# A change to a kernel

A Trainium2 kernel in raw Bass. Each change is traced through the code before it is run; then its result is given, and at the end why.

## The inputs

The reference program's inputs, by name, type and shape:

~~~text
x: float32 [64, 32, 256]
cond_2048: float32 [64, 256]
L0_cond_ada_w: float32 [256, 1536]
L0_cond_ada_b: float32 [1536]
L0_cond_qkv_w: float32 [256, 6144]
L0_cond_qkv_b: float32 [6144]
L0_cond_out_w: float32 [2048, 256]
L0_cond_out_b: float32 [256]
L0_cond_ffn_w1: float32 [256, 1024]
L0_cond_ffn_b1: float32 [1024]
L0_cond_ffn_w2: float32 [1024, 256]
L0_cond_ffn_b2: float32 [256]
L1_cond_W_ih: float32 [256, 768]
L1_cond_W_hh: float32 [256, 768]
L1_cond_b_ih: float32 [768]
L1_cond_b_hh: float32 [768]
L2_cond_rms_weight: float32 [256]
L2_cond_Wk: float32 [256, 256]
L2_cond_Wo: float32 [256, 256]
L2_cond_ln_gamma: float32 [256]
L2_cond_ln_beta: float32 [256]
L3_cond_coupling: float32 [256, 256]
L3_cond_bias: float32 [256]
~~~

## The kernel

This version passes the check below. Parts that the changes do not touch are left out, as marked.

~~~python
import numpy as np
import concourse.bass as bass
from concourse import mybir
F32 = mybir.dt.float32
F32R = mybir.dt.float32r
BF16 = mybir.dt.bfloat16
ACT = mybir.ActivationFunctionType
ALU = mybir.AluOpType
AX = mybir.AxisListType
P = 128
B, T, D = 64, 32, 256
KC = D // P
TOK = B * T
NG = 4
GT = TOK // NG
GB = B // NG
NT = GT // P
BT = P // T
HEADS, DH = 16, 128
NU = 4
HU = HEADS // NU
INNER = HEADS * DH
MLP = 4 * D
MC = MLP // P
NBLK, BLK = 8, T // 8
DT, EPSILON, ALPHA, BETA, CLAMP = 0.01, 0.08, 0.7, 0.8, 20.0
LN_EPS = 1e-6
WARM_GRU, WARM_START = 10, 12
C_ = DT / 2
A_ = EPSILON * C_
SHIFT = ALPHA / BETA
K2 = 1 - A_ * BETA
K3 = 1 - A_ * BETA * K2
K4 = 1 - 2 * A_ * BETA * K3
K5 = 1 - (A_ * BETA / 3) * (1 + 2 * K2 + 2 * K3 + K4)
W1 = (A_ * C_ / 3) * (1 - BETA * (2 * A_ - 2 * A_ ** 2 * BETA + 2 * A_ ** 3 * BETA ** 2))
W2 = (A_ * C_ / 3) * (2 - BETA * (2 * A_ - 2 * A_ ** 2 * BETA))
W3 = (A_ * C_ / 3) * (2 - 2 * A_ * BETA)
W4 = A_ * C_ / 3
Q_IN_Z3, Q_IN_Z4, Q2_IN_Z4 = 1 + 2 * A_ ** 2 * BETA * C_, 1 + 2 * A_ ** 3 * BETA ** 2 * C_, 1 + 2 * A_ ** 2 * BETA * C_
assert np.float32(Q_IN_Z3) == np.float32(Q_IN_Z4) == np.float32(Q2_IN_Z4) == np.float32(1)
VEC = {}
_at = 0
for _name, _n in (("ada_b", 12), ("qkv_b", 48), ("out_b", 2), ("ffn_b1", 8), ("ffn_b2", 2), ("b_ih", 6),
                  ("b_hh", 6), ("rms_w", 2), ("ln_gamma", 2), ("ln_beta", 2), ("l3_bias", 2)):
    VEC[_name] = _at
    _at += _n
NVEC = _at
SHIFT1, SCALE1, GATE1, SHIFT2, SCALE2, GATE2 = range(6)
ADA_FIRST = 4
IDLE_LOAD, IDLE_FIRST = 40, 16
SOFT = ("max", "sub", "sum", "recip", "norm", "tr0", "tr1", "tr2", "tr3")
GATE = ("gate0", "add0", "gate1", "add1")
FIRST_GATES = (0, 1, 2, 4, 3, 5)
LN2_MOD = ("norm", "scale0", "scale1", "shift0", "shift1")
SUMS1 = NG - 2
LAG = 2
GRU_PE = ("r0", "r1", "z0", "hn0", "z1", "hn1")
GRU_DVE = ("pre_r0", "pre_r1", "pre_z0", "r_hn0", "pre_n0", "z_h0", "pre_z1", "zc_n0", "r_hn1", "h0", "pre_n1",
           "z_h1", "zc_n1", "h1")
GRU_ACT = ("r0", "z0", "zc0", "n0", "r1", "zc1", "z1", "n1")
# ... lines 62 to 71 stand in the diff
            "mul0", "att0", "att1", "recip", "awo")
POOL_PE = ("score06", "rms06", "score7", "rms7", "blocks0", "blocks1", "sum")
POOL_ACT = ("copy0", "square0", "copy1", "square1", "ln06", "inv06", "sq06", "square7", "ln7", "inv7", "sq7", "exp", "blocks1")
RK_FIRST = ("V3", "V4", "sq1", "V5", "D1a", "D1b")
LOG_EXP, EXP_TANH = "natural_log_exp_and_others", "exp_and_others"
OLD = NBLK - 1
RK_START = 3
RK_ACT_START = 2 - 5
def at(step, events, name):
    return step * len(events) + events.index(name) + 1
def rk_pool_count(step, name):
    return 1 + at(step, RK_POOL, name) - (1 if step >= 0 else 0)
def build(nc, xT, cond, ada_w, qkv_w, out_w, ffn_w1, ffn_w2, w_ih, w_hh, wk, wo, coup, vecs, out):
    from contextlib import ExitStack
    ctx = ExitStack()
    base = (nc.sbuf_base + 127) // 128 * 128
    end = nc.sbuf_usable_end
    KB = 1024
    def place(name, shape, dtype, offset):
        size = (int(np.prod(shape[1:])) * (2 if dtype == BF16 else 4) + 31) // 32 * 32
        assert offset + size <= end, (name, offset + size, end)
        return nc.alloc_sbuf_tensor_at(name, shape, dtype, offset=offset), offset + size
    def row(at_, *tiles):
        made = []
        for name, shape, dtype in tiles:
            t, at_ = place(name, shape, dtype, at_)
            made.append(t)
        return (*made, at_)
    with ctx:
        x_all, ada, vec, cnd, ones, eps_t, gb, idle, ones_r, perm = row(
            base, ("x_all", [P, KC, TOK], F32), ("ada", [P, 12, B], F32), ("vec", [P, NVEC], F32),
            ("cnd", [P, KC, B], F32), ("ones", [P, P], F32),
            ("eps_t", [P, 8], F32), ("gb", [P, 8], F32), ("idle", [P, P], BF16), ("ones_r", [P, P], F32R))
        W_hi, W_lo, a_w = row(perm, ("W_hi", [P, NU, KC, 3, HU * DH], F32R), ("W_lo", [P, NU, KC, 3, HU * DH], F32R))
        (wo_hi, wo_lo, stage, rs, x_hi0, x_lo0, x_hi1, x_lo1, qk, V, Pr, BD, o_hi, o_lo, mx, sm, a_end) = row(
            a_w, ("wo_hi", [P, HEADS, D], F32R), ("wo_lo", [P, HEADS, D], F32R), ("stage", [P, 3, HU * DH], F32),
            ("rs", [P, GT], F32),
            ("x_hi0", [P, KC, GT], F32R), ("x_lo0", [P, KC, GT], F32R),
            ("x_hi1", [P, KC, GT], F32R), ("x_lo1", [P, KC, GT], F32R),
            ("qk", [P, 2, 2, GT], F32), ("V", [P, NT, HU * DH], F32), ("Pr", [P, NT * HU, T], F32),
            ("BD", [P, NT * HU, P], F32), ("o_hi", [P, 2, GT], F32R), ("o_lo", [P, 2, GT], F32R),
            ("mx", [P, NT * HU], F32), ("sm", [P, NT * HU], F32))
        x_off = a_w + 32 * KB + 6 * KB + 2 * KB
        sq0, xc0, sq1, xc1, x_end = row(x_off, ("sq0", [P, KC, GT], F32), ("xc0", [P, KC, GT], F32),
                                        ("sq1", [P, KC, GT], F32), ("xc1", [P, KC, GT], F32))
        x_hi, x_lo, xc, sq = (x_hi0, x_hi1), (x_lo0, x_lo1), (xc0, xc1), (sq0, sq1)
        q_off = perm + 2 * 48 * KB + 32 * KB + 6 * KB + 4 * KB * 2 + 2 * KB + 8 * KB
        early, early_end = place("early", [P, 3, HU * DH], F32, x_off + 8 * KB)
        assert early_end <= x_end
        ada_sb, _ = place("ada_sb", [P, KC, 6 * D], F32, q_off)
        (f1_raw, f2_raw, f1_hi, f1_lo, g_hi, f2_hi, f2_lo, m_hi0, m_lo0, g_lo, m_hi1, m_lo1, f_w) = row(
            perm, ("f1_raw", [P, KC, MLP], F32), ("f2_raw", [P, MC, D], F32),
            ("f1_hi", [P, KC, MLP], F32R), ("f1_lo", [P, KC, MLP], F32R), ("g_hi", [P, MC, GT], F32R),
            ("f2_hi", [P, MC, D], F32R), ("f2_lo", [P, MC, D], F32R),
            ("m_hi0", [P, KC, GT], F32R), ("m_lo0", [P, KC, GT], F32R), ("g_lo", [P, MC, GT], F32R),
            ("m_hi1", [P, KC, GT], F32R), ("m_lo1", [P, KC, GT], F32R))
        m_hi, m_lo = (m_hi0, m_hi1), (m_lo0, m_lo1)
        assert f_w <= a_w
        (xtb, xtb_end) = row(a_w, ("xtb", [P, KC, T + 1, B], F32))
        (xorig, fc, fsq, frs, gel, ysc, ih_raw, hh, ih_hi, ih_lo, wk_sb, wo_sb, cp, blk, blk_part, f_end) = row(
            xtb_end, ("xorig", [P, KC, TOK], F32), ("fc", [P, KC, GT], F32),
            ("fsq", [P, KC, GT], F32), ("frs", [P, GT], F32), ("gel", [P, 2, GT], F32), ("ysc", [P, KC, GT], F32),
            ("ih_raw", [P, KC, 3 * D], F32), ("hh", [P, KC, 3 * D], F32),
            ("ih_hi", [P, KC, 3 * D], F32R), ("ih_lo", [P, KC, 3 * D], F32R),
            ("wk_sb", [P, KC, D], F32), ("wo_sb", [P, KC, D], F32), ("cp", [P, KC, D], F32),
# ... lines 137 to 148 left out
        (wqr, wo_c, wo_m, s_mx, s_rs, att, awo_sb, blk_old, s_end) = row(
            perm + 80 * KB, ("wqr", [P, KC, P], F32), ("wo_c", [P, KC, D], F32), ("wo_m", [P, KC], F32), ("s_mx", [P, 2, B], F32),
# ... lines 151 to 153 left out
        RKN = ("q", "qraw", "q2", "q3", "q4", "w", "w4", "Z2", "Z3", "Z4", "E1", "U3", "U4", "V3", "V4", "m", "b4", "P", "D0", "D1", "D2", "th0", "th1")
        rk = {}
        off = xtb_end
        for n in RKN:
            rk[n], off = place("rk_" + n, [P, KC, B], F32, off)
        cpc, ident, db, off = row(off, ("cpc", [P, KC, D], F32), ("ident", [P, P], F32), ("db", [P, 8], F32))
        assert off <= xtb_end + 24 * KB
        ps = ctx.enter_context(nc.psum_tensor("ps", [P, 8, 512], F32))
        PJ = (0, 1)
        SB = 2
        OB = (3, 4)
        YB = (5, 6)
        TB = 7
# ... lines 167 to 170 left out
        RK_PSUM = (("t3", 0, 0), ("U2", 0, 1), ("s1", 0, 2), ("s2", 0, 3),
                   ("s3", 0, 2), ("s4", 0, 3), ("qsq", 1, 0), ("V5", 6, 0))
        for n, bank, slot in RK_PSUM:
            rk[n] = ps[:, bank, KC * B * slot:KC * B * (slot + 1)].rearrange("p (c b) -> p c b", b=B)
        RK_BANK = ((SB, OB[0]), (OB[1], YB[0]))
        R_BANK, Z_BANK, N_BANK = (SB, OB[0]), (OB[1], YB[0]), (YB[1], TB)
        BLK_OUT = (TB, SB)
        MEAN_BANK, VAR_BANK = (*PJ, *PJ), (OB[0], TB, *PJ)
# ... lines 179 to 207 left out
        rk_pe, rk_act, rk_dve, rk_pool, rk0, db_done, id_ones, id_done, stored = (sem(n) for n in (
            "rk_pe", "rk_act", "rk_dve", "rk_pool", "rk0", "db_done", "id_ones", "id_done", "stored"))
        rk_th0, rk_first = sem("rk_th0"), sem("rk_first")
# ... lines 211 to 213 left out
        def ada_rows(which, g, c=None):
            lo = 2 * which
            bs = bass.ds(g * GB, GB) if not isinstance(g, int) else slice(g * GB, g * GB + GB)
            if c is not None:
                return ada[:, lo + c, bs].unsqueeze(2).to_broadcast([P, GB, T])
            return ada[:, lo:lo + 2, bs].unsqueeze(3).to_broadcast([P, KC, GB, T])
# ... lines 220 to 230 left out
        def batch_part(tile, c, lo, hi):
            return tile[:, c, 0:GT].rearrange("p (t b) -> p t b", b=B)[:, :, lo:hi]
# ... lines 233 to 244 left out
        def _(sp):
            def flat(tile):
                return tile[:, :, :].rearrange("p a b -> p (a b)")
            first = ADA_FIRST * P
            sp.dma_start(x_all[:, :, 0:GT], xT[:, :, 0:GT]).then_inc(ld_x0, 16)
            sp.dma_start(cnd[:, :, :], cond).then_inc(ld_v, 16)
            sp.dma_start(ada_sb[:, :, 0:first], ada_w[:, :, 0:first]).then_inc(ld_ada, 16)
# ... lines 252 to 254 left out
            sp.dma_start(ada_sb[:, :, first:], ada_w[:, :, first:]).then_inc(ld_ada2, 16)
# ... lines 256 to 258 left out
            for u in range(1, NU + 1):
# ... lines 260 to 268 left out
                sp.dma_start(stage[:, 0:2, :].rearrange("p a b -> p (a b)"),
                             out_w[:, HU * (u - 1) * D:HU * u * D]).then_inc(ld_stage, 16)
# ... lines 271 to 284 left out
            for i, (lo, hi) in enumerate(((0, 8), (8, 16), (16, 24), (24, T - 1))):
                sp.wait_ge(rk_pool, rk_pool_count(hi, "store"))
                sp.dma_start(out[:, :, lo:hi, :], xtb[:, :, lo:hi, :]).then_inc(stored, 16)
# ... lines 288 to 291 left out
        def _(pe):
            start_counts(pe, "pe")
            def three(out_, pairs, first=True, last=True):
                n = 3 * len(pairs)
                i = 0
                for lh, ll, rh, rl in pairs:
                    for lhsT, rhs in ((lh, rh), (ll, rh), (lh, rl)):
                        r = pe.matmul(out_, lhsT, rhs, start=first and i == 0, stop=last and i == n - 1)
                        i += 1
                return r
            def stat(src, s):
                for c in range(KC):
                    r = pe.matmul(ps[:, TB, :], ones[:, :], src[c], start=c == 0, stop=c == KC - 1)
                r.then_inc(s, 1)
            def stat_of_sum(src, s):
                pe.wait_ge(ones_done, 1)
                pe.matmul(ps[:, TB, :], ones_r[:, :], src[:, 1, :], start=True, stop=False)
                pe.matmul(ps[:, TB, :], ones_r[:, :], src[:, 0, :], start=False, stop=True).then_inc(s, 1)
# ... lines 310 to 334 left out
            def proj(n, ng, u, piece):
# ... lines 336 to 354 left out
                else:
                    t, hs = "qk".index(kind), slice(i * DH, i * DH + DH)
                    tiles = [(W_hi[:, u, c, t, hs], W_lo[:, u, c, t, hs], xh[:, c, :], xl[:, c, :]) for c in range(KC)]
                    if n == 0 and p == 0:
                        three(o, tiles[0:1], last=False)
                        pe.wait_ge(x1_lo, 1)
                        r = three(o, tiles[1:], first=False)
# ... lines 362 to 385 left out
            def head_sum(U, u, h, g):
# ... lines 387 to 392 left out
                for c in range(KC):
                    cs = slice(c * P, c * P + P)
                    r = three(ps[:, YB[c], :], [(wo_hi[:, k, cs], wo_lo[:, k, cs], o_hi[:, h % 2, :], o_lo[:, h % 2, :])],
                              first=k == 0, last=k == HEADS - 1)
                r.then_inc(out_done, 1)
            def ada_tiles(lo, hi, home):
                for j in range(lo, hi):
# ... lines 400 to 470 left out
            def down(k):
# ... lines 472 to 482 left out
                for c in range(KC):
                    cs = slice(c * P, c * P + P)
                    r = three(ps[:, ACC[g][c], :], [(f2_hi[:, m, cs], f2_lo[:, m, cs], g_hi[:, m, :], g_lo[:, m, :])],
                              first=m == 0, last=m == MC - 1)
# ... lines 487 to 490 left out
            def norm_sum(u, g, last):
                if last:
# ... lines 493 to 511 left out
            def keep_warm(n, bank=TB):
                for _ in range(n):
                    pe.matmul(ps[:, bank, 0:P], idle[:, :], idle[:, :], start=True, stop=True)
            def input_gates(j, lo, hi):
                for i in range(lo, hi):
# ... lines 517 to 534 left out
            def state_tile(t, part, c, k, bank, twice=True):
                ms = slice((KC * part + c) * P, (KC * part + c) * P + P)
                h_ = ht[:, t % 2, k, :]
                if twice:
# ... lines 539 to 593 left out
                state_tile(t, 0, 1, 1, R_BANK, False).then_inc(gru_pe, 1)
                state_tile(t, 1, 0, 1, Z_BANK).then_inc(gru_pe, 1)
                state_tile(t, 2, 0, 1, N_BANK, False).then_inc(gru_pe, 1)
                state_tile(t, 1, 1, 0, Z_BANK)
                state_tile(t, 1, 1, 1, Z_BANK).then_inc(gru_pe, 1)
                state_tile(t, 2, 1, 0, N_BANK)
                state_tile(t, 2, 1, 1, N_BANK, False).then_inc(gru_pe, 1)
                if t == 0:
                    pe.wait_ge(iw_lo, 1)
                    input_gates(0, 0, 36)
                j, s_ = t // 8, t % 8
                if j < NG - 1:
                    input_gates(j + 1, GI_STEPS[s_ - 1] if s_ else 0, GI_STEPS[s_])
                else:
                    pool_ahead(t)
            pe.wait_ge(h0, 1)
            pe.wait_ge(gel_done, 2 * MC * NG)
            for t in range(T):
                recur(t)
            def keys7_mm():
                pe.wait_ge(blk7, 1)
                for c in range(KC):
                    for k in range(KC):
                        r = pe.matmul(ps[:, SB, c * B:c * B + B], wk_sb[:, k, c * P:c * P + P], blk[:, k, OLD, :],
                                      start=k == 0, stop=k == KC - 1)
                r.then_inc(p_keys, 1)
            def score7():
                pe.wait_ge(p_dve, at(0, POOL_DVE, "copy7"))
                for k in range(KC):
                    r = pe.matmul(ps[:, OB[1], 0:B], wqr[:, k, :], keys[:, k, OLD * B:], start=k == 0, stop=k == KC - 1)
                r.then_inc(p_pe, 1)
            def rms7():
                pe.wait_ge(p_act, at(0, POOL_ACT, "square7"))
                for k in range(KC):
                    r = pe.matmul(ps[:, OB[0], 0:B], ones[:, :], keys2[:, k, OLD * B:], start=k == 0, stop=k == KC - 1)
                r.then_inc(p_pe, 1)
            def blocks_out(c, k):
                r = pe.matmul(ps[:, BLK_OUT[c], :], wo_c[:, k, c * P:c * P + P],
                              blk[:, k, :, :].rearrange("p n b -> p (n b)"), start=k == 0, stop=k == KC - 1)
                if k == KC - 1:
                    r.then_inc(p_pe, 1)
            def weight_sum():
                pe.wait_ge(id_done, 1)
                pe.wait_ge(p_act, at(0, POOL_ACT, "exp"))
                pe.wait_ge(p_dve, at(0, POOL_DVE, "scaled7"))
                for n in range(NBLK):
                    r = pe.matmul(ps[:, OB[0], 0:B], ident[:, :], s_at[:, n, :], start=n == 0, stop=n == NBLK - 1)
                r.then_inc(p_pe, 1)
            def variance(j):
                rows = yt2[:, :, 8 * j:8 * j + 8, :]
                if j in (1, 2):
                    pe.wait_ge(p_pair, j)
                    pe.matmul(ps[:, VAR_BANK[j], :], ones[:, :], rows[:, 0].rearrange("p t b -> p (t b)"), start=True,
                              stop=True).then_inc(p_var, 1)
                    return
                pe.wait_ge(p_sq, j + 1)
                for c in range(KC):
                    r = pe.matmul(ps[:, VAR_BANK[j], :], ones[:, :], rows[:, c].rearrange("p t b -> p (t b)"),
                                  start=c == 0, stop=c == KC - 1)
                r.then_inc(p_var, 1)
            def twice(ap):
                return ap.unsqueeze(1).to_broadcast([P, 2, B])
# ... lines 656 to 668 stand in the diff
                tanh_done(t, k, "b")
# ... lines 670 to 675 stand in the diff
                coupled(k, 1, 0, False, False)
# ... lines 677 to 682 stand in the diff
            rms7()
            blocks_out(0, 1)
            blocks_out(1, 0)
            blocks_out(1, 1)
            pe.wait_ge(rk_th0, KC)
            pe.wait_ge(p_dve, at(0, POOL_DVE, "scaled7"))
            for c in range(KC):
                coupled(1, c, 0, True, False)
                coupled(1, c, 1, False, False)
            weight_sum()
            mean_mm(2)
            mean_mm(3)
            for j in range(4):
                variance(j)
# ... lines 697 to 720 stand in the diff
            def ln_square(g):
                act.wait_ge(ln_dve, 2 * g + 1)
                act.activation(sq[g % 2][:, :, :], xc[g % 2][:, :, :], ACT.Square).then_inc(ln_act, 1)
            def ln_sqrt(g):
                act.wait_ge(ln_pe, 2 * g + 2)
                if g == 1:
                    act.wait_ge(x1_lo, 1)
                if g > 1:
                    act.wait_ge(ln_pool, 3 * (g - 1))
                act.activation(rs[:, :], ps[:, TB if g else OB[1], :], ACT.Sqrt, bias=eps_t[:, 0:1]).then_inc(ln_act, 1)
            def high(g):
                act.wait_ge(ln_pool, 3 * g)
                act.activation(x_hi[g % 2][:, :, :], xc[g % 2][:, :, :], ACT.Copy).then_inc(x1_hi, 1)
            def query(n, u, h):
                act.wait_ge(proj_done, 12 * n + 2 * h + 1)
                if h >= 2 or n:
                    act.wait_ge(scores_done, 4 * n + h - 1)
                else:
                    act.wait_ge(ada_mm, 2)
                act.activation(qk[:, 0, h % 2, :], ps[:, PJ[0], :], ACT.Identity,
                               bias=col("qkv_b", HU * u + h)).then_inc(act_evac, 1)
            def value(n, i):
                act.wait_ge(proj_done, 12 * n + 8 + i + 1)
                if n:
                    act.wait_ge(pv_done, 1 + 4 * n)
                act.activation(V[:, i, :], ps[:, PJ[0], :], ACT.Copy).then_inc(act_evac, 1)
            def exp(U):
                act.wait_ge(soft, len(SOFT) * U + 2)
                act.activation(Pr[:, :, :], Pr[:, :, :], ACT.Exp, scale=DH ** -0.5).then_inc(exp_done, 1)
            def out_high(U, u, h):
                act.wait_ge(pv_done, 1 + 4 * U + h + 1)
                act.wait_ge(out_done, 1 + 4 * U + max(h - 1, 0))
                act.activation(o_hi[:, h % 2, :], ps[:, OB[h % 2], :], ACT.Identity,
                               bias=col("qkv_b", 2 * HEADS + HU * u + h)).then_inc(ohi_done, 1)
            act.preload_act_table(ACT.Sqrt)
            act.wait_ge(consts, 1)
            for c in range(KC):
                act.wait_ge(*((ln_dve, 1) if c else (cen0, 1)))
                act.activation(sq[0][:, c, :], xc[0][:, c, :], ACT.Square).then_inc(ln_act if c else sqr0, 1)
            ln_sqrt(0)
            for c in range(KC):
                act.wait_ge(mod0, 3 + 3 * c)
                act.activation(x_hi[0][:, c, :], xc[0][:, c, :], ACT.Copy).then_inc(hi0, 1)
            act.preload_act_table(ACT.Exp)
            for h in range(HU):
                query(0, 0, h)
            value(0, 0)
            exp(0)
            value(0, 2)
            def l2_square(g):
                act.wait_ge(l2_dve, 2 * g + 1)
                act.activation((fsq if g else sq[0])[:, :, :], (fc if g else xc[0])[:, :, :], ACT.Square).then_inc(l2_act, 1)
            def l2_sqrt(g):
                act.wait_ge(l2_pe, 2 * g + 2)
                if g > 1:
                    act.wait_ge(l2_mod, at(g - 2, LN2_MOD, "norm"))
                act.activation((frs if g else rs)[:, :], ps[:, TB, :], ACT.Sqrt, bias=eps_t[:, 0:1]).then_inc(l2_act, 1)
            def m_high(g):
                if g == 0:
                    act.wait_ge(proj_done, 12 * (NU * (NG - 1) + 2))
                if g == 1:
                    act.wait_ge(proj_done, 12 * NU * NG)
# ... lines 783 to 796 left out
            def attention(g, last):
                for u in range(NU):
                    U = NU * g + u
                    n, un = U + 1, (u + 1) % NU
                    project = not (last and u == NU - 1)
# ... lines 802 to 810 left out
                    if u == 0 and not last:
                        ln_square(g + 1)
                    if u == 1 and not last:
                        ln_sqrt(g + 1)
                    if u == 2 and not last:
                        high(g + 1)
                    if u == 0 and last:
                        l2_square(0)
                    if u == 1 and last:
                        l2_sqrt(0)
                    if u == 2 and last:
# ... lines 822 to 824 left out
                    if u == 2 and last:
# ... lines 826 to 865 left out
            def recur(t):
# ... lines 867 to 878 left out
                def first(*numbers):
# ... lines 880 to 882 left out
                first(0, 1)
                reset(0)
                first(2)
# ... lines 886 to 888 left out
                first(3)
                candidate(0)
                reset(1)
                first(4)
# ... lines 893 to 895 left out
                first(5)
# ... lines 897 to 906 left out
            def first_tanh():
                act.wait_ge(rk_dve, RK_START - 1)
                for c in range(KC):
                    act.activation(rk["th1"][:, c, :], rk["qraw"][:, c, :], ACT.Tanh).then_inc(rk_th0, 1)
            def first_scaled():
                for name, factor in (("V3", K3), ("V4", K4)):
                    act.activation(rk[name][:, :, :], rk["P"][:, :, :], ACT.Copy, scale=factor).then_inc(rk_first, 1)
                act.activation(rk["w4"][:, :, :], rk["qraw"][:, :, :], ACT.Square, scale=(C_ / 3) ** 0.5).then_inc(rk_first, 1)
# ... lines 915 to 939 left out
            act.activation(rk["V5"][:, :, :], rk["P"][:, :, :], ACT.Copy, scale=K5).then_inc(rk_first, 1)
# ... lines 941 to 951 left out
            def drive(t):
                if t in (8, 16, 24):
                    act.wait_ge(p_fin, t // 8)
                for c in range(KC):
                    act.activation(rk[f"D{t % 3}"][:, c, :], xtb[:, c, min(t, T), :], ACT.Identity, scale=C_,
                                   bias=db[:, c:c + 1]).then_inc(rk_first if t == 1 else rk_act, 1)
            def scaled(name, factor):
                act.activation(rk[name][:, :, :], rk["P"][:, :, :], ACT.Copy, scale=factor).then_inc(rk_act, 1)
# ... lines 960 to 972 left out
            for t in range(T):
                def dve_done(name, step=t):
                    act.wait_ge(rk_dve, RK_START + at(step, RK_DVE, name))
                def tanhs(k, src, step, names):
                    for c in range(KC):
                        if step >= 0:
                            dve_done(names[c], step)
                        act.activation(rk[f"th{k % 2}"][:, c, :], rk[src][:, c, :], ACT.Tanh).then_inc(rk_act, 1)
                def square(src, factor):
                    act.activation(rk["qsq"][:, :, :], rk[src][:, :, :], ACT.Square, scale=factor ** 0.5).then_inc(rk_act, 1)
                if t:
                    dve_done("P", t - 1)
                    scaled("V5", K5)
                    tanhs(1, "qraw", t - 1, ("qa", "qb"))
                    dve_done("q")
                    square("q", C_ / 3)
                    scaled("V4", K4)
                tanhs(2, "q2", t, ("q2a", "q2b"))
                square("q2", C_ / 3)
# ... lines 992 to 995 left out
                tanhs(3, "q3", t, ("q3a", "q3b"))
                square("q3", 2 * C_ / 3)
                drive(t + 2)
                tanhs(4, "q4", t, ("q4a", "q4b"))
                square("q4", C_ / 9)
# ... lines 1001 to 1004 left out
        def _(dve):
            start_counts(dve, "dve")
            dve.memset(idle[:, :], 0.0)
            dve.memset(ones[:, :], 1.0 / D)
# ... lines 1009 to 1011 left out
            def ln_center(g):
# ... lines 1013 to 1017 left out
                dve.tensor_tensor(xc[g % 2][:, :, :], group(x_all, g),
                                  ps[:, TB, :].unsqueeze(1).to_broadcast([P, KC, GT]), ALU.subtract).then_inc(ln_dve, 1)
# ... lines 1020 to 1064 left out
            def l2_center(g):
# ... lines 1066 to 1070 left out
                dve.tensor_tensor((fc if g else xc[0])[:, :, :], group(x_all, g),
                                  ps[:, TB, :].unsqueeze(1).to_broadcast([P, KC, GT]), ALU.subtract).then_inc(l2_dve, 1)
# ... lines 1073 to 1109 left out
            def ada_add(lo, hi, home):
                for j in range(lo, hi):
# ... lines 1112 to 1115 left out
            for c in range(KC):
                dve.tensor_tensor(xc[0][:, c, :], group(x_all, 0, c), ps[:, TB, :], ALU.subtract).then_inc(ln_dve if c else cen0, 1)
# ... lines 1118 to 1149 left out
            def attention(g, last):
                for u in range(NU):
                    U = NU * g + u
                    n, un = U + 1, (u + 1) % NU
                    project = not (last and u == NU - 1)
# ... lines 1155 to 1163 left out
                    if u == 0 and not last:
                        ln_center(g + 1)
                    if u == 0 and last:
# ... lines 1167 to 1169 left out
                    if u == 1 and not last:
                        ln_recip(g + 1)
                    if u == 2 and not last:
                        low(g + 1)
                    if u == 1 and last:
                        l2_recip(0)
                    if u == 2 and last:
# ... lines 1177 to 1266 left out
            step("wo_mean", dve.tensor_scalar(wo_m[:, :], wo_m[:, :], 1.0 / D, None, ALU.mult))
            done("wo_mean")
            step("wo_c", dve.tensor_tensor(wo_c[:, :, :], wo_sb[:, :, :], wo_m[:, :].unsqueeze(2).to_broadcast([P, KC, D]),
                                           ALU.subtract))
            def prepare_rk(t):
                if t == 1:
                    dve.wait_ge(ffn_out, KC * NG)
                    dve.tensor_scalar(db[:, 0:KC], vec[:, VEC["l3_bias"]:VEC["l3_bias"] + KC], C_, -C_ * SHIFT, ALU.mult,
                                      ALU.add).then_inc(db_done, 1)
                if t == 2:
                    dve.tensor_scalar(cpc[:, :, :], cp[:, :, :], C_, None, ALU.mult)
                if t == 3:
                    dve.tensor_copy(rk["qraw"][:, :, :], cnd[:, :, :])
                if t == 4:
                    dve.tensor_scalar(rk["P"][:, :, :], cnd[:, :, :], C_, -C_ * SHIFT, ALU.mult, ALU.add).then_inc(rk_dve, 1)
# ... lines 1282 to 1285 left out
            def recur(t):
# ... lines 1287 to 1291 left out
                def mine(name):
                    dve.wait_ge(gru_dve, at(t, GRU_DVE, name))
# ... lines 1294 to 1306 left out
                def pre_n(c):
                    mine(f"r_hn{c}")
# ... lines 1309 to 1315 left out
                def state(c):
                    if t > 1:
                        dve.wait_ge(gru_out, t - 1)
                    mine(f"zc_n{c}")
                    dve.tensor_tensor(new[:, c, :], zn[:, c, :], zh[:, c, :], ALU.add).then_inc(gru_dve, 1)
                def inputs(first, later):
                    if t % 8 == 0:
                        dve.wait_ge(gi_act, 6 * (t // 8) + (later if t else first))
# ... lines 1324 to 1354 left out
                dve.wait_ge(p_act, at(0, POOL_ACT, name))
            resid = s_wb[:, :, :].rearrange("p n b -> p (n b)")
            def scored(part, cols, score_ps, rms_ps):
                act_done_(f"inv{part}")
                dve.wait_ge(p_pe, at(0, POOL_PE, f"score{part}"))
                step(f"scaled{part}", dve.tensor_tensor(scores_[:, cols], score_ps, s_rs[:, cols], ALU.mult))
                act_done_(f"sq{part}")
                step(f"resid{part}", dve.scalar_tensor_tensor(resid[:, cols], rms_ps, LN_EPS, s_r2[:, cols], ALU.add, ALU.mult))
                done(f"resid{part}")
                step(f"score{part}", dve.scalar_tensor_tensor(scores_[:, cols], resid[:, cols], 3.0, scores_[:, cols],
                                                              ALU.subtract, ALU.mult))
            dve.wait_ge(p_keys, KC + 1)
            step("copy7", dve.tensor_copy(keys[:, :, OLD * B:], ps[:, SB, 0:KC * B].rearrange("p (c b) -> p c b", b=B)))
            scored("06", old, ps[:, PJ[0], 0:OLD * B], ps[:, PJ[1], 0:OLD * B])
            done("score06")
            step("max06", dve.reduce_max(s_mx[:, 1, :], s_sc[:, 0:OLD, :].rearrange("p n b -> p b n"), axis=AX.X))
            scored("7", new, ps[:, OB[1], 0:B], ps[:, OB[0], 0:B])
            done("score7")
            step("score_max", dve.tensor_tensor(s_mx[:, 1, :], s_mx[:, 1, :], s_sc[:, OLD, :], ALU.max))
            done("score_max")
            step("score_sub", dve.tensor_tensor(s_at[:, :, :], s_sc[:, :, :], s_mx[:, 1, :].unsqueeze(1).to_broadcast(spread),
                                                ALU.subtract))
            act_done_("exp")
            dve.wait_ge(p_pe, at(0, POOL_PE, "blocks0"))
            step("mul0", dve.tensor_tensor(s_wb[:, :, :], ps[:, BLK_OUT[0], :].rearrange("p (n b) -> p n b", b=B), s_at[:, :, :],
                                           ALU.mult))
            done("mul0")
            step("att0", dve.reduce_sum(att[:, 0, :], s_wb[:, :, :].rearrange("p n b -> p b n"), axis=AX.X))
            dve.wait_ge(p_mul1, 1)
            step("att1", dve.reduce_sum(att[:, 1, :], s_wb1[:, :, :].rearrange("p n b -> p b n"), axis=AX.X))
            dve.wait_ge(p_pe, at(0, POOL_PE, "sum"))
            step("recip", dve.reciprocal(s_mx[:, 0, :], ps[:, OB[0], 0:B]))
            done("recip")
            awo = ps[:, SB, 0:KC * B].rearrange("p (c b) -> p c b", b=B)
            sum_inverse = s_mx[:, 0, :].unsqueeze(1).to_broadcast([P, KC, B])
            step("awo", dve.tensor_tensor(awo, att[:, :, :], sum_inverse, ALU.mult))
            dve.tensor_tensor(awo_sb[:, :, :], att[:, :, :], sum_inverse, ALU.mult).then_inc(p_awo, 1)
            done("awo")
            def add_att(j):
                dve.wait_ge(p_cen, 2 * j + 2)
                for c in range(KC):
                    rows = yt[:, c, 8 * j:8 * j + 8, :]
                    r = dve.tensor_tensor(rows, rows, awo[:, c, :].unsqueeze(1).to_broadcast([P, 8, B]), ALU.add)
                r.then_inc(p_y, 1)
            add_att(0)
            center(2, 0)
            center(2, 1)
            add_att(2)
            center(3, 0)
            center(3, 1)
            add_att(3)
            dve.wait_ge(p_dev, 2)
            for c in range(KC):
                r = dve.scalar_tensor_tensor(quarter(yt, 0, c), quarter(yt, 0, c), col("ln_gamma", c), ps[:, VAR_BANK[0], :],
                                             ALU.mult, ALU.mult)
            r.then_inc(p_norm, 1)
            dve.wait_ge(p_norm, 1)
            dve.wait_ge(p_beta, 1)
            dve.tensor_tensor(quarter(xtb, 0), quarter(xtb, 0), quarter(yt, 0), ALU.add).then_inc(rk0, 1)
            r_ = {n: rk[n][:, :, :] for n in rk}
            STT = dve.scalar_tensor_tensor
            M, Ad, Su = ALU.mult, ALU.add, ALU.subtract
# ... lines 1417 to 1422 stand in the diff
                def pool(name, step=t):
                    dve.wait_ge(rk_pool, rk_pool_count(step, name))
                def act_done(name):
                    dve.wait_ge(rk_act, RK_ACT_START + at(t, RK_ACT, name))
                def coupling(k, c):
                    dve.wait_ge(rk_pe, 8 * t + 2 * (k - 1) + c + 1)
                    return ps[:, RK_BANK[k % 2][c], 0:B]
                def half(name, c):
                    return rk[name][:, c, :]
                def inc(r):
                    r.then_inc(rk_dve, 1)
                if t:
                    mine("qb", t - 1)
                    inc(dve.tensor_scalar(r_["q"], r_["qraw"], CLAMP, -CLAMP, ALU.min, ALU.max))
                else:
                    inc(dve.tensor_copy(r_["q"], r_["qraw"]))
# ... lines 1439 to 1451 stand in the diff
                inc(dve.tensor_tensor(half("q2", 1), coupling(1, 1), half("w", 1), Su))
                pool("U3", t - 1)
                inc(STT(r_["t3"], r_["q"], 0.5, r_["U3"], M, Ad))
# ... lines 1455 to 1464 stand in the diff
                inc(dve.tensor_tensor(half("q3", 1), coupling(2, 1), half("w", 1), Su))
# ... lines 1466 to 1472 stand in the diff
                inc(STT(r_["w"], r_["qsq"], -2 * C_, r_["q3"], Ad, M))
                a3 = coupling(3, 0)
                mine("w3")
                inc(STT(half("q4", 0), a3, 2.0, half("w", 0), M, Su))
                inc(STT(half("q4", 1), coupling(3, 1), 2.0, half("w", 1), M, Su))
# ... lines 1478 to 1494 stand in the diff
            for c in range(KC):
                dve.wait_ge(rk_pe, 8 * T - KC + c + 1)
                dve.wait_ge(rk_dve, ended + 1)
                inc(STT(rk["qraw"][:, c, :], ps[:, RK_BANK[0][c], 0:B], 1 / 3, rk["w4"][:, c, :], M, Su))
            for c in range(KC):
                dve.wait_ge(rk_dve, ended + 2 + c)
                inc(dve.tensor_scalar(rk["q"][:, c, :], rk["qraw"][:, c, :], CLAMP, -CLAMP, ALU.min, ALU.max))
            for c in range(KC):
                dve.wait_ge(rk_dve, ended + 4 + c)
                r = dve.tensor_tensor(xtb[:, c, T - 1, :], xtb[:, c, T - 1, :], rk["q"][:, c, :], ALU.add)
            r.then_inc(last_row, 1)
        @block.gpsimd
        def _(pool):
            TT, TS = pool.tensor_tensor, pool.tensor_scalar
            def modulate(buf, factors, which_scale, which_shift, g, s_dve, s_pool, before=0):
                pool.wait_ge(s_dve, 2 * (g + before) + 2)
                TT(buf[:, :, :], buf[:, :, :], factors[:, :].unsqueeze(1).to_broadcast([P, KC, GT]), ALU.mult).then_inc(s_pool, 1)
                pool.wait_ge(s_pool, 3 * g + 1)
                b4 = buf[:, :, :].rearrange("p c (b t) -> p c b t", t=T)
                for i, (which, op) in enumerate(((which_scale, ALU.mult), (which_shift, ALU.add))):
                    for c in range(KC):
                        r = TT(b4[:, c], b4[:, c], ada_rows(which, g + before, c), op)
                    r.then_inc(s_pool, 1)
                    if i == 0:
                        pool.wait_ge(s_pool, 3 * g + 2)
            first = (BD[:, 0:12, :].rearrange("p a b -> p (a b)"), stage[:, :, :].rearrange("p a b -> p (a b)"))
            for kc in range(KC):
                pool.wait_ge(ld_w[kc], 16)
                TS(W_hi[:, 0, kc, :, :].rearrange("p a b -> p (a b)"), first[kc], 1.0, 0.0, ALU.mult, ALU.add).then_inc(w_hi0, 1)
            pool.wait_ge(w_hi0, 1)
            TT(W_lo[:, 0, 0, 0:2, :].rearrange("p a b -> p (a b)"), first[0][:, 0:2 * HU * DH],
               W_hi[:, 0, 0, 0:2, :].rearrange("p a b -> p (a b)").bitcast(F32), ALU.subtract).then_inc(w_lo0, 1)
            pool.wait_ge(ada_dn, 1)
            pool.wait_ge(x1_lo, 1)
            pool.wait_ge(w_hi0, 2)
            for kc in range(KC):
                TT(W_lo[:, 0, kc, 2, :], first[kc][:, 2 * HU * DH:], W_hi[:, 0, kc, 2, :].bitcast(F32), ALU.subtract).then_inc(w_v, 1)
            n = 0
            def split(hi, lo, src):
                nonlocal n
                pool.wait_ge(*((ld_stage, 16 * n) if n else (ld_early, 16)))
                TS(hi, src, 1.0, 0.0, ALU.mult, ALU.add).then_inc(pool_w, 1)
                pool.wait_ge(pool_w, 2 * n + 1)
                TT(lo, src, hi.bitcast(F32), ALU.subtract).then_inc(pool_w, 1)
                n += 1
            flat = stage[:, :, :].rearrange("p a b -> p (a b)")
            for u in range(1, NU + 1):
                for kc in range(KC if u < NU else 0):
                    split(W_hi[:, u, kc, :, :].rearrange("p a b -> p (a b)"),
                          W_lo[:, u, kc, :, :].rearrange("p a b -> p (a b)"), flat if n else early[:, :, :].rearrange("p a b -> p (a b)"))
                hs = slice(HU * (u - 1), HU * u)
                split(wo_hi[:, hs, :].rearrange("p a b -> p (a b)"), wo_lo[:, hs, :].rearrange("p a b -> p (a b)"),
                      flat[:, 0:HU * D])
            parts = 0
            def split_sum(a, b, to, to_r, done):
                nonlocal parts
                TT(to[:, 0, :], a, b, ALU.add).then_inc(sum_part, 1)
                pool.wait_ge(sum_part, 2 * parts + 1)
                TS(to_r[:, 1, :], to[:, 0, :], 1.0, 0.0, ALU.mult, ALU.add).then_inc(sum_part, 1)
                pool.wait_ge(sum_part, 2 * parts + 2)
                TT(to_r[:, 0, :], to[:, 0, :], to_r[:, 1, :].bitcast(F32), ALU.subtract).then_inc(done, 1)
# ... lines 1556 to 1581 left out
            def ffn_low(lo, hi, src, unit, s_w):
                pool.wait_ge(proj_done, 12 * (NU * (NG - 1) + unit))
                pool.wait_ge(s_w, 1)
                TT(lo[:, :, :], src[:, :, :], hi[:, :, :].bitcast(F32), ALU.subtract).then_inc(s_w, 1)
# ... lines 1586 to 1669 left out
            r_ = {n: rk[n][:, :, :] for n in rk}
            pool.memset(r_["m"], 1.0).then_inc(id_ones, 1)
            pool.wait_ge(id_ones, 1)
            pool.affine_select(ident[:, :], rk["m"][:, :, :].rearrange("p c b -> p (c b)"), [[-1, P]], ALU.is_equal, 0.0, base=0,
# ... lines 1674 to 1707 left out
            TT(r_["U3"], r_["D0"], r_["V3"], ALU.subtract).then_inc(rk_pool, 1)
            pool.wait_ge(rk0, 1)
            def keep(t):
                if t in (8, 16, 24):
                    pool.wait_ge(p_fin, t // 8)
                pool.wait_ge(rk_dve, RK_START + at(t + 1, RK_DVE, "q"))
                TT(xtb[:, :, t, :], xtb[:, :, t, :], r_["q"], ALU.add).then_inc(rk_pool, 1)
            for t in range(T):
                drow, dnext = r_[f"D{t % 3}"], r_[f"D{(t + 1) % 3}"]
                def dve_(name):
                    pool.wait_ge(rk_dve, RK_START + at(t, RK_DVE, name))
# ... lines 1719 to 1726 left out
                TT(r_["U4"], drow, r_["V4"], ALU.subtract).then_inc(rk_pool, 1)
                dve_("q2b")
                TT(r_["m"], r_["q2"], r_["q"], ALU.subtract).then_inc(rk_pool, 1)
                pool.wait_ge(rk_pool, rk_pool_count(t, "m"))
                TT(r_["b4"], r_["U4"], r_["m"], ALU.add).then_inc(rk_pool, 1)
                if t < 18:
                    dve_("Z4")
                    late_rows(t)
                if t + 1 < T:
                    act_("V3")
                    TT(r_["U3"], dnext, r_["V3"], ALU.subtract).then_inc(rk_pool, 1)
# ... lines 1738 to 1740 left out
def kernel(**inputs):
# ... lines 1742 to 1745 left out
    arrays = {
        "xT": _features(a["x"].reshape(TOK, D).T),
# ... lines 1748 to 1750 left out
        "out_w": _features(a["L0_cond_out_w"]).reshape(P, HEADS * D),
# ... lines 1752 to 1769 left out
    return np.ascontiguousarray(o.transpose(3, 2, 1, 0)).reshape(B, T, D)
~~~

## The check

Each version is built for the chip and then run in the instruction-level simulator with its race detector on. The run must end, and the outputs must be finite and agree with the reference within bounds. A version can fail by a data race, a semaphore race, a deadlock, NaN or inf, wrong values, a read of memory that it has not written, or a refusal by the build. The simulator fills memory that was never written with NaN and refuses most reads of bytes that still belong to an earlier tile.

## Change 1, to the kernel above

~~~diff
--- before.py
+++ after.py
@@ -62,10 +62,10 @@
 GI_STEPS = (4, 9, 13, 18, 22, 27, 31, 36)
 RK_ACT = ("V5", "th1a", "th1b", "sq1", "V4", "th2a", "th2b", "sq2", "th3a", "th3b", "sq3", "Da", "Db", "th4a", "th4b",
           "sq4", "V3")
-RK_DVE = ("q", "U2", "Z2", "w1", "q2a", "q2b",
-          "t3", "s1", "Z3", "w2", "q3a", "q3b",
+RK_DVE = ("q", "U2", "w1", "Z2", "q2a", "q2b",
+          "t3", "s1", "w2", "Z3", "q3a", "q3b",
           "s2", "Z4", "s3", "w3", "q4a", "q4b",
-          "s4", "P", "w4", "E1", "qa", "qb")
+          "s4", "w4", "P", "qa", "E1", "qb")
 RK_POOL = ("store", "U4", "m", "b4", "U3")
 POOL_DVE = ("score_vec", "wo_sum", "wqr", "wo_mean", "wo_c", "copy7", "scaled06", "resid06", "score06", "max06", "scaled7", "resid7", "score7",
             "score_max", "score_sub",
@@ -656,13 +656,15 @@
             def coupled(k, c, kk, first, last):
                 th, w = rk[f"th{k % 2}"][:, kk, :], cpc[:, kk, c * P:c * P + P]
                 if last:
-                    return pe.matmul(ps[:, RK_BANK[k % 2][c], 0:B], w, th, start=first, stop=last)
-                return pe.matmul(ps[:, RK_BANK[k % 2][c], 0:2 * B], w, twice(th), start=first, stop=last)
+                    return pe.matmul(ps[:, RK_BANK[k % 2][c], 0:B], w, th, start=first, stop=last, skip_group_check=True)
+                return pe.matmul(ps[:, RK_BANK[k % 2][c], 0:2 * B], w, twice(th), start=first, stop=last, skip_group_check=True)
             def linear(k, z):
                 for c in range(KC):
-                    pe.matmul(ps[:, RK_BANK[k % 2][c], 0:2 * B], ident[:, :], twice(rk[z][:, c, :]), start=True, stop=False)
+                    pe.matmul(ps[:, RK_BANK[k % 2][c], 0:2 * B], ident[:, :], twice(rk[z][:, c, :]), start=True, stop=False, skip_group_check=True)
             def tanh_done(t, k, half):
                 pe.wait_ge(rk_act, RK_ACT_START + at(t, RK_ACT, f"th{k}{half}"))
+            def fill(columns):
+                pe.matmul(ps[:, TB, 0:columns], ident[:, :], cpc[:, 0, 0:columns], start=True, stop=True)
             def chunks_in_turn(t, k):
                 tanh_done(t, k, "a")
                 coupled(k, 0, 0, False, False)
@@ -670,6 +672,7 @@
                 coupled(k, 0, 1, False, True).then_inc(rk_pe, 1)
                 coupled(k, 1, 0, False, False)
                 coupled(k, 1, 1, False, True).then_inc(rk_pe, 1)
+                fill(192)
             def chunks_together(t, k):
                 tanh_done(t, k, "a")
                 coupled(k, 0, 0, False, False)
@@ -677,6 +680,8 @@
                 tanh_done(t, k, "b")
                 coupled(k, 0, 1, False, True).then_inc(rk_pe, 1)
                 coupled(k, 1, 1, False, True).then_inc(rk_pe, 1)
+                fill(192)
+                fill(P)
             keys7_mm()
             blocks_out(0, 0)
             score7()
@@ -697,24 +702,21 @@
             def first_evaluation():
                 pe.wait_ge(rk_dve, RK_START)
                 for c in range(KC):
-                    pe.matmul(ps[:, RK_BANK[1][c], 0:B], ident[:, :], rk["E1"][:, c, :], start=False, stop=True).then_inc(rk_pe, 1)
+                    pe.matmul(ps[:, RK_BANK[1][c], 0:B], ident[:, :], rk["E1"][:, c, :], start=False, stop=True, skip_group_check=True).then_inc(rk_pe, 1)
             for t in range(T):
                 if t:
                     pe.wait_ge(rk_dve, RK_START + at(t - 1, RK_DVE, "E1"))
-                    linear(1, "E1")
                     chunks_together(t, 1)
                 else:
                     first_evaluation()
                 pe.wait_ge(rk_dve, RK_START + at(t, RK_DVE, "Z2"))
-                linear(2, "Z2")
                 if t == 0:
+                    linear(2, "Z2")
                     keep_warm(WARM_START)
                 chunks_in_turn(t, 2)
                 pe.wait_ge(rk_dve, RK_START + at(t, RK_DVE, "Z3"))
-                linear(3, "Z3")
                 chunks_together(t, 3)
                 pe.wait_ge(rk_dve, RK_START + at(t, RK_DVE, "Z4"))
-                linear(4, "Z4")
                 chunks_in_turn(t, 4)
         @block.scalar
         def _(act):
@@ -1417,6 +1419,9 @@
             dve.wait_ge(rk_dve, RK_START - 1)
             dve.wait_ge(rk_act, 2)
             dve.tensor_tensor(r_["E1"], r_["D0"], r_["P"], Su).then_inc(rk_dve, 1)
+            def seed(k):
+                lo = RK_BANK[k % 2][0]
+                return ps[:, lo:lo + KC, 0:B]
             for t in range(T):
                 def mine(name, step=t):
                     dve.wait_ge(rk_dve, RK_START + at(step, RK_DVE, name))
@@ -1439,13 +1444,13 @@
                 if t == 0:
                     dve.wait_ge(p_dev, 5)
                 inc(STT(r_["U2"], r_["P"], -K2, r_[f"D{t % 3}"], M, Ad))
-                mine("U2")
-                inc(STT(r_["Z2"], r_["q"], 1 - A_ * C_, r_["U2"], M, Ad))
                 if t:
                     act_done("sq1")
                 else:
                     dve.wait_ge(rk_first, 1 + RK_FIRST.index("sq1"))
                 inc(STT(r_["w"], r_["qsq" if t else "w4"], -(C_ + 1), r_["q"], Ad, M))
+                mine("U2")
+                inc(STT(seed(2) if t else r_["Z2"], r_["q"], 1 - A_ * C_, r_["U2"], M, Ad))
                 a1 = coupling(1, 0)
                 mine("w1")
                 inc(dve.tensor_tensor(half("q2", 0), a1, half("w", 0), Su))
@@ -1455,10 +1460,11 @@
                 if t == 0:
                     dve.wait_ge(rk_first, 1 + RK_FIRST.index("V5"))
                 inc(STT(r_["s1"], r_["q"], W1, r_["V5"], M, Ad))
+                act_done("sq2")
+                mine("q2b")
+                inc(STT(r_["w"], r_["qsq"], -C_, r_["q2"], Ad, M))
                 mine("t3")
-                inc(STT(r_["Z3"], r_["q2"], -A_ * C_, r_["t3"], M, Ad))
-                act_done("sq2")
-                inc(STT(r_["w"], r_["qsq"], -C_, r_["q2"], Ad, M))
+                inc(STT(seed(3), r_["q2"], -A_ * C_, r_["t3"], M, Ad))
                 a2 = coupling(2, 0)
                 mine("w2")
                 inc(dve.tensor_tensor(half("q3", 0), a2, half("w", 0), Su))
@@ -1466,7 +1472,7 @@
                 pool("b4")
                 inc(STT(r_["s2"], r_["q2"], W2, r_["s1"], M, Ad))
                 mine("q3b")
-                inc(STT(r_["Z4"], r_["q3"], 2 * (1 - A_ * C_), r_["b4"], M, Ad))
+                inc(STT(seed(4), r_["q3"], 2 * (1 - A_ * C_), r_["b4"], M, Ad))
                 mine("s2")
                 inc(STT(r_["s3"], r_["q3"], W3, r_["s2"], M, Ad))
                 act_done("sq3")
@@ -1478,17 +1484,17 @@
                 mine("q4b")
                 if t < T - 1:
                     inc(STT(r_["s4"], r_["q4"], W4, r_["s3"], M, Ad))
-                    mine("s4")
-                    inc(dve.tensor_scalar(r_["P"], r_["s4"], C_ * (CLAMP - SHIFT), C_ * (-CLAMP - SHIFT), ALU.min, ALU.max))
                 act_done("sq4")
                 inc(STT(r_["w4"], r_["qsq"], -(C_ + 1) / 3, r_["q4"], Ad, M))
                 if t == T - 1:
                     break
-                mine("P")
-                inc(dve.tensor_tensor(r_["E1"], r_[f"D{(t + 1) % 3}"], r_["P"], Su))
+                mine("s4")
+                inc(dve.tensor_scalar(r_["P"], r_["s4"], C_ * (CLAMP - SHIFT), C_ * (-CLAMP - SHIFT), ALU.min, ALU.max))
                 a4 = coupling(4, 0)
                 mine("w4")
                 inc(STT(half("qraw", 0), a4, 1 / 3, half("w4", 0), M, Su))
+                mine("P")
+                inc(dve.tensor_tensor(seed(1), r_[f"D{(t + 1) % 3}"], r_["P"], Su))
                 inc(STT(half("qraw", 1), coupling(4, 1), 1 / 3, half("w4", 1), M, Su))
             ended = RK_START + at(T - 1, RK_DVE, "q4b")
             dve.wait_ge(p_fin, 3)
~~~

### Trace

1. Hunks in diff order:
 - `RK_DVE` is reordered: w1 before Z2, w2 before Z3, and the tail becomes s4, w4, P, qa, E1, qb. This touches waits on `rk_dve` by name.
 - `coupled` and `linear` gain `skip_group_check=True`. A new `fill(columns)` writes bank TB=7.
 - `chunks_in_turn` ends in `fill(192)`; `chunks_together` ends in `fill(192)` and `fill(P)`.
 - The PE loop drops `linear` for k=1, 3, 4 and keeps k=2 only at t=0.
 - DVE gets `seed(k)`, a PSUM view of two banks, columns 0:B.
 - Z2 (t>0), Z3, Z4 and E1 are written to the seed; w1, w2, w4 and P are moved.

2. Counts. The DVE code now increments in the order q, U2, w1, Z2, q2a, q2b, t3, s1, w2, Z3, q3a, q3b, s2, Z4, s3, w3, q4a, q4b, s4, w4, P, qa, E1, qb. That is 24 names, equal to the list position by position. At t=0, `at(0,"Z2")`=4, so PE waits for 3+4=7. At t=1, Z2 is 24+4=28, a wait for 31. In the last step s4 is skipped, so w4 is `ended + 1`, which the tail waits for. The counts agree.

3. `seed` addresses. `RK_BANK = ((2,3),(4,5))`. For k=2 and 4, `lo`=2 gives banks 2:4; for k=1 and 3, `lo`=4 gives banks 4:6. The view is [P,2,64], matching `r_["q"]`, F32. The Trainium skill's PSUM page lets VectorE write 4-byte dtypes to PSUM and take at most one PSUM tensor input. Z2 reads q (SBUF) and U2 (bank 0); Z3 reads q2 and t3 (bank 0); Z4 reads q3 and b4 (both SBUF); E1 reads D and P (both SBUF). One PSUM input at most, so all are legal.

4. Does a matmul with start=False add onto the DVE seed, or overwrite it? The Trainium skill's PSUM page says VectorE writes do not change the written-bits, and a matmul without the first flag accumulates where a bit is set. So the bits of columns 0:B must be set in all four banks before the first seed.
 - Banks 4, 5: `coupled(1, c, 0, True, False)` runs before the loop with start=True over 0:2*B. It clears each bank's bits and sets columns 0:128 on all partitions. The first seed there is Z3 at t=0.
 - Banks 2, 3: `linear(2, "Z2")` at t=0 has start=True over 0:2*B. The first seed there is Z4 at t=0.
 The opening flag is therefore present once per bank.

5. Could a later start=True clear those bits? After the `coupled(1,…,True,…)` calls PE issues `weight_sum` (bank 3), `mean_mm(2)` and `mean_mm(3)` (MEAN_BANK 0, 1), `variance` (banks 3, 7, 0, 1), then `first_evaluation` with start=False. None is in bank 4 or 5, and the bank 3 uses precede `linear(2)`. In the loop, only `keep_warm` and `fill` still start groups, both in bank 7. The bits survive to t=31.

6. Columns B:2B. The wide matmuls still write 0:2*B and nothing resets the upper half any more, so it accumulates over all the steps. It began from a start=True write, and tanh is bounded, so it stays finite. `coupling` returns only `0:B`. Harmless.

7. Seed against earlier readers and PE writers.
 - seed(2), t=1: `mine("qb", 0)` precedes q. qb itself followed `coupling(4, 1)`, the last PE increment of k=4 (8). Both banks are read and PE's writes there are finished.
 - seed(3): the new `mine("q2b")` stands before w2. q2b used `coupling(1,1)`, so k=1 is finished and read.
 - seed(4): `mine("q3b")` stands before it, after `coupling(2,1)`.
 - seed(1): `mine("q4b")` and later `mine("P")` stand before it, after `coupling(3,1)`.
 A middle trip, t=10, repeats t=1 with larger counts.

8. Seed against the PE consumer. PE waits for Z2, Z3 and Z4 by name before each `chunks_…`, and for E1 of t-1 before `chunks_together(t, 1)`. E1 is position 23, after qa, so PE cannot pass on qa alone. RAW is ordered on all four.

9. Bank conflicts. While seed(1) writes banks 4, 5, PE may still run k=4 in bank 3 or `fill` in bank 7. While qa reads bank 2, PE writes bank 3. Seeds 2 to 4 overlap only fills. ACT writes qsq (bank 1) and V5 (bank 6). No shared bank.

10. `fill`: is bank 7 still needed? VAR_BANK[1] is TB, and its readers are partly left out. At t=0 `keep_warm(WARM_START)` already overwrites columns 0:128 of bank 7 with zeros, after the wait for Z2, and DVE passes `dve.wait_ge(p_dev, 5)` before U2 and so before Z2. Every loop fill but those after `first_evaluation` follows that point in PE order, and `first_evaluation` issues no fill. BLK_OUT[0] was read by mul0 far earlier. Columns 128:192 belong to the same 512-column results. Operands: `ident` is covered by the earlier `id_done` wait in `weight_sum`; `cpc[:, 0, 0:192]` lies within 256 and was already read by `coupled(1, …)`.

11. Moved waits, deadlock. w1 waits for sq1; ACT reaches sq1 after P and qa, qb of t-1 and q of t, none needing Z2. w2 waits for sq2, which needs q2a and q2b only. P now follows sq4, which needs q4b; the `RK_ACT` order puts V3, the reader of P, after sq4, and V5 of the next step later still. PE k=4 needs Z4 and th4, and qb is after E1, whose own wait is for P. No cycle.

12. Data hazards of the moves. w1 overwrites `w` after `mine("qb")`, long after q4b read it; w2 overwrites it after `mine("q2b")`. qsq: ACT's sq2 follows q2b, which follows w1's read; sq3 follows q3b, after w2; sq4 follows q4b, after w3; the next sq1 waits for q, whose count includes w4. P is rewritten after V4, already covered since sq2 comes after V4 on ACT. `mine("s4")` still precedes P. D for E1 at t is overwritten only by `drive(t + 4)` in step t+2. th0/th1 rewrites still depend on DVE results that waited for the PE reads.

13. Values. The identity product of Z added to the coupling equals the seed plus the coupling. At t=0, k=1 keeps `rk["E1"]` through `first_evaluation`, and k=2 keeps `r_["Z2"]` through `linear`; both tiles are still written there. The group check is disabled on the seeded chains, and `fill` is a closed group.

14. No fault is met. The riskiest access is the first start=False matmul onto a DVE seed. It is closed by the start=True in `coupled(1, c, 0, True, False)` for banks 4, 5 and by `linear(2, "Z2")` at t=0 for banks 2, 3. The remaining doubt is the unseen readers of bank 7, which `keep_warm` bounds. The forecast is a pass.

Verdict before the run: it passes the check (chance of passing: 90 in 100).

### Result

The version failed with a data race.

~~~text
RaceCondition: Single-core race (core 0)
READ(rk_q_144) without proper synchronization with prior op WRITE(rk_q_144) which is DVE instruction #932, but this READ is only synchronized with DVE instructions through #930.
Prior Instruction I-10303 : DVE TensorCopy out=[dt.float32@rk_q_144_set:[[128, 128], [1, 128]]] in=[dt.float32@rk_qraw_145_set:[[128, 128], [1, 128]]]  update:S[rk_dve]++1
Current Instruction I-10307 : DVE TensorScalarPtr wait:S[rk_first]>=3 out=[dt.float32@rk_w_149_set:[[128, 128], [1, 128]]] in=[dt.float32@rk_w4_150_set:[[128, 128], [1, 128]], -1.005, dt.float32@rk_q_144_set:[[128, 128], [1, 128]]] op0=AluOpType.add reverse0=False op1=AluOpType.mult reverse1=False apply_transpose=False is_tensor_scalar_addr=False is_scalar_tensor_tensor=True is_tensor_tensor_scan=False negate_second_output=False  update:S[rk_dve]++1
~~~

## Trying a fix

The message: DVE's `TensorScalarPtr`, w1 of step 0, reads `rk_q` while ordered only through DVE #930; `rk_q` is written by `TensorCopy` #932, the `t == 0` form of q. Before the change, `mine("U2")` preceded w1, and its count, 3+2=5, included q. The change moved that wait below w1. At t=0 only `rk_first` >= 3 remains between U2 and w1, and ACT's sq1 there squares `qraw`, so it says nothing of q. From t=1 sq1 follows `dve_done("q")`, so `act_done("sq1")` carries q. Program order on DVE is no substitute. w1 needs a wait for q, count 4 at t=0. `mine("q")` directly before w1 supplies it and leaves U2's wait with Z2. The moved w2, w4, P and E1 have `mine` waits covering their inputs.

~~~diff
--- before.py
+++ after.py
@@ -1449,4 +1449,5 @@
                 else:
                     dve.wait_ge(rk_first, 1 + RK_FIRST.index("sq1"))
+                mine("q")
                 inc(STT(r_["w"], r_["qsq" if t else "w4"], -(C_ + 1), r_["q"], Ad, M))
                 mine("U2")
~~~

The wait reaches `RK_START + at(t, RK_DVE, "q")`, so w1 follows the write of q in every step. No increment is added and all counts stand. U2's uncounted increment is issued before the new wait; the passing kernel has the same form, with s2 before `mine("q3b")`. No deadlock arises, since q precedes the wait on the same engine. The remaining risk is a second fault on the PSUM seeds or in left-out lines, hidden by this early one. Chance of passing: 85 in 100.

The patched version passed the check.

The run confirms that one wait for q before w1 clears the race, and no second fault showed; the patched version was not run on a chip. The patch cures the fault and keeps the whole change; from t=1 the wait is redundant. The phrase "`mine` waits covering their inputs" above is too wide: `qsq` for w2 and w4, and the `D` row of E1, are written by ACT, so no `mine` wait covers them; `qsq` comes through `act_done`. No other place to mend shows.

## Why change 1 failed

The deciding rule is on the Trainium skill's VectorE page: queue order on VectorE does not order a read after a write. What protected w1 before the change was `mine("U2")`, a wait for a later count that took in q.

Chip harm is unclear. The page reports stale same-engine reads, but also that one intervening VectorE op removed them in its measured cases, and U2 intervenes here.

The trace in hindsight. Step 11 is the first wrong step that bears on the failure: "w1 waits for sq1; ACT reaches sq1 after P and qa, qb of t-1 and q of t". That holds only for t > 0. The printed `else` branch gives w1 another semaphore at t = 0, and `first_scaled`, which raises it, contains no wait for q.

Step 12 also argued from `mine("qb")`, which stands under `if t`, so the first trip was again left out. For w1 it examined the overwrite of `w` and the read of qsq, but never the read of `r_["q"]`. The move across `mine("U2")` was checked for deadlock and overwrites, not for the operands that this wait had covered.

Two earlier slips do not bear on the failure. In step 5, `first_evaluation` does write banks 4 and 5, though with `start=False`, and `linear(2, "Z2")` also starts groups inside the loop at t = 0. In step 9, "Seeds 2 to 4 overlap only fills" is false: each of them can overlap the matmuls of the preceding stage, which run in the other pair of banks, so that no bank is shared.

The counts of step 2 hold: 7 at t = 0 and 31 at t = 1. The forecast of step 14 falls with step 11; the patched version passes with the seeds and fills unaltered.

To carry over. When a VectorE instruction is moved ahead of a semaphore wait, list each operand that the wait covered, by name or through a later count, and recheck it in every branch, the first trip with its own semaphore included.
